# A change to a kernel

A Trainium2 kernel in raw Bass. Each change is traced through the code before it is run; then its result is given, and at the end why.

## The inputs

From the reference program:

~~~python
kernel_name = 'mk_cond_seq_d4_seqx_r4_9128f4'
~~~

The reference program's inputs, by name, type and shape:

~~~text
x: float32 [64, 64, 256]
cond_1024: float32 [64, 256]
fside_BxSx3_0: float32 [64, 64, 3]
L0_cond_W_mod: float32 [256, 1536]
L0_cond_b_mod: float32 [1536]
L0_cond_W_qkv: float32 [256, 3072]
L0_cond_W_out: float32 [1024, 256]
L0_cond_b_out: float32 [256]
L0_cond_W1: float32 [256, 1024]
L0_cond_b1: float32 [1024]
L0_cond_W2: float32 [1024, 256]
L0_cond_b2: float32 [256]
L1_cond_norm1_w: float32 [256]
L1_cond_qkv_w: float32 [768, 256]
L1_cond_q_norm_w: float32 [16]
L1_cond_k_norm_w: float32 [16]
L1_cond_proj_w: float32 [256, 256]
L1_cond_proj_b: float32 [256]
L1_cond_norm2_w: float32 [256]
L1_cond_w1: float32 [682, 256]
L1_cond_w3: float32 [682, 256]
L1_cond_w2: float32 [256, 682]
L1_cond_ada_w: float32 [1536, 256]
L1_cond_ada_b: float32 [1536]
L2_cond_in_proj_w: float32 [768, 256]
L2_cond_in_proj_b: float32 [768]
L2_cond_out_w: float32 [256, 256]
L2_cond_out_b: float32 [256]
L2_cond_mlp_w1: float32 [1024, 256]
L2_cond_mlp_b1: float32 [1024]
L2_cond_mlp_w2: float32 [256, 1024]
L2_cond_mlp_b2: float32 [256]
L2_cond_film_w: float32 [1536, 256]
L2_cond_film_b: float32 [1536]
L2_cond_tg_fc_w: float32 [1024, 256]
L2_cond_tg_fc_b: float32 [1024]
L2_cond_tg_out_w: float32 [256, 512]
L2_cond_tg_out_b: float32 [256]
L3_cond_ln_g: float32 [256]
L3_cond_ln_b: float32 [256]
L3_cond_W1: float32 [256, 256]
L3_cond_b1: float32 [256]
L3_cond_W2: float32 [256, 8192]
L3_cond_b2: float32 [8192]
~~~

## The kernel

This version passes the check below. Parts that the changes do not touch are left out, as marked.

~~~python
import numpy as np
import concourse.bass as bass
from concourse import mybir
from contextlib import ExitStack
F32 = mybir.dt.float32
F32R = mybir.dt.float32r
ACT = mybir.ActivationFunctionType
ALU = mybir.AluOpType
AXX = mybir.AxisListType.X
LN_EXP = "natural_log_exp_and_others"
P = 128
B, T, D = 64, 64, 256
# ... lines 13 to 17 left out
TL = CH // P
# ... lines 19 to 23 left out
MLP = 1024
SWI = 682
SWIP = 768
# ... lines 27 to 29 left out
SH_A, SC_A, G_A, SH_M, SC_M, G_M = range(6)
# ... lines 31 to 33 left out
    def at(self, n):
        return n + self.base
    def passed(self, n):
        self.base += n
def cond_stack_kernel(nc, io):
    ctx = ExitStack()
    with ctx:
# ... lines 41 to 59 left out
        BC = {"b_out0": 0, "b2_0": 2, "b_out1": 4, "b_out2": 6, "b2_2": 8, "b_tgo": 10, "b1_0": 12, "b1_2": 20, "zero": 28}
# ... lines 61 to 69 left out
        out_ready, out_taken, x_added = count("out_ready"), count("out_taken"), count("x_added")
        w_in, w_hi, w_lo, w_lp, w_lv = count("w_in"), count("w_hi"), count("w_lo"), count("w_lp"), count("w_lv")
        wt_in = [count(f"wt_in{i}") for i in range(3)]
        d_in = count("d_in")
# ... lines 74 to 80 left out
        a_ps, g_act, g_hi, g_lo, g_used, g_mul, g_act2 = [
            count(n) for n in ("a_ps", "g_act", "g_hi", "g_lo", "g_used", "g_mul", "g_act2")]
# ... lines 83 to 99 left out
        with nc.Block() as block:
            @block.sync
# ... lines 102 to 201 left out
            def at(self, c, n):
                return self.base[c] + n
# ... lines 204 to 336 left out
        def x_final(eng, c):
            eng.wait_ge(x_added.h, x_added.at(c + 1))
# ... lines 339 to 350 left out
        def residual_dve(dve, c, l, i_g, bcol, bank):
            dve.wait_ge(x_added.h, x_added.at(c))
            for m in range(DH):
                residual_half(c, l, m, i_g, bcol, bank)
        def residual_half(c, l, m, i_g, bcol, bank):
            nc.vector.scalar_tensor_tensor(
# ... lines 357 to 359 left out
                op0=ALU.add, op1=ALU.mult).then_inc(out_taken.h, 1)
        def residual_pool(pool, c):
            pool.wait_ge(out_taken.h, out_taken.at(2 * c + 2))
            nc.gpsimd.tensor_tensor(spare[:, 0:1], RT[:, 0, 0:1], RT[:, 1, 0:1], ALU.add).then_inc(spare_done.h, 1)
            pool.wait_ge(spare_done.h, spare_done.at(1))
            nc.gpsimd.tensor_tensor(X[:, :, tok(c)], X[:, :, tok(c)], RT[:], ALU.add).then_inc(x_added.h, 1)
# ... lines 366 to 389 left out
        def attention0(st, nxt):
            if True:
# ... lines 392 to 528 left out
                        if not (isinstance(gr, int) and gr < 2):
                            dve.wait_ge(o_ps.h, o_ps.at(2 * gr - 2))
                        for a, b in ((0, 0), (1, 0), (0, 1), (1, 1)):
                            last = nc.vector.tensor_copy(v_dst(jj, 1, a, b), v_src(1, a, b))
                        last.then_inc(vd_sb.h, 1)
                M_NORM, M_HH, M_HL = 2, 4, 6
                M_XH, M_MEAN, M_D, M_SQ, M_SQH = 3, 4, 5, 5, 6
                M_VAR = 1
                def steps(step, residual):
                    def body(c, p, more):
                        for j in range(2, PAIRS):
                            step(c, j, p, more)
                        for j in range(2):
                            step(c + 1, j, 1 - p, more, tail=True)
                        residual(c)
# ... lines 544 to 550 stand in the diff
                        mod_weights_half(sp, 0)
                        st.weights.load(sp, 0)
                        mod_weights_half(sp, 1)
                        x_chunk(sp, 1)
                        st.weights.load(sp, 1)
                        x_chunk(sp, 2)
                        sp.wait_ge(m_ps.h, m_ps.at(2))
                        mod_weights(sp, 1)
                        st.weights.load(sp, 2)
                        x_chunk(sp, 3)
                        sp.wait_ge(m_ps.h, m_ps.at(3))
                        mod_weights(sp, 2)
                        for c in range(4, NCH):
                            x_chunk(sp, c)
                        sp.wait_ge(k_ps.h, k_ps.at(NCH * PAIRS))
                        wt.load_all(sp)
                    @block.tensor
                    def _(pe):
# ... lines 569 to 594 left out
                        def step(c, j, p, more, tail=False, first=False):
# ... lines 596 to 648 left out
                            if not first:
                                jo = (j - 2) % PAIRS
                                pe.wait_ge(ot_hi.h, ot_hi.at(g - 1)); pe.wait_ge(ot_lo.h, ot_lo.at(g - 1))
                                if jo == 0:
                                    st.weights.ready(pe, st.weights.all())
                                    pe.wait_ge(out_taken.h, out_taken.at(2 * c))
# ... lines 655 to 657 left out
                                last.then_inc(out_ready.h, 1)
# ... lines 659 to 677 left out
                    @block.scalar
                    def _(act):
# ... lines 680 to 704 left out
                        def step(c, j, p, more, tail=False, first=False):
# ... lines 706 to 710 left out
                            if not first:
                                act.wait_ge(ot_ps.h, ot_ps.at(g - 1))
                                act.wait_ge(out_ready.h, out_ready.at(g - 2))
# ... lines 714 to 745 left out
                    @block.vector
                    def _(dve):
# ... lines 748 to 838 left out
                        def residual(c):
                            dve.wait_ge(out_ready.h, out_ready.at((c + 1) * PAIRS))
                            residual_dve(dve, c, 0, G_A, BC["b_out0"], O2)
# ... lines 842 to 850 left out
                    @block.gpsimd
# ... lines 852 to 880 left out
                for c in (q_ps, k_ps, q_sb, ka_sb, s_ready, s_max, s_sub, p_exp, p_sum, p_rec, pt_ps, pt_sb, o_ps, o_sb,
                          ot_ps, ot_hi, ot_lo, out_ready, v_ps):
                    c.passed(n)
                va_sb.passed(n // 2); vd_sb.passed(n // 2)
                out_taken.passed(2 * NCH); x_added.passed(NCH)
        def feed_forward_plan(tag, front, kind, n_m, ins1, in2, off_w1, off_w2, by_dve=()):
            st = Stage(front, None)
            n_in = len(ins1)
            size = DH * n_m * P * 4
            st.tag, st.kind, st.n_m = tag, kind, n_m
            W1 = st.W1 = [[place(f"W1{tag}_{a}{i}", [P, DH, n_m * P], off_w1 + (2 * a + i) * size, F32R) for i in range(2)] for a in range(n_in)]
            W2 = st.W2 = [place(f"W2{tag}_{i}", [P, n_m, D], off_w2 + i * n_m * D * 4, F32R) for i in range(2)]
            W1f = [place(f"W1{tag}_{a}f", [P, DH, n_m * P], off_w1 + (2 * a + 1) * size) for a in range(n_in)]
            W2f = place(f"W2{tag}_f", [P, n_m, D], off_w2 + n_m * D * 4)
            w2 = in2.rearrange("(m p) n -> p m n", p=P)
            step_w = 512 if (n_m * P) % 512 == 0 else 384
            groups = [[(ins1[a][k * P:(k + 1) * P, n:n + step_w], W1[a][0][:, k, n:n + step_w], W1[a][1][:, k, n:n + step_w], W1f[a][:, k, n:n + step_w])
                       for n in range(0, n_m * P, step_w) for a in range(n_in) for k in range(DH)],
                      [(w2[:, m:m + 2], W2[0][:, m:m + 2], W2[1][:, m:m + 2], W2f[:, m:m + 2]) for m in range(0, n_m, 2)]]
            st.weights = Weights(groups, by_dve)
# ... lines 901 to 906 stand in the diff
                gate = kind == "gate"
                h_free = lambda e, c: None if isinstance(c, int) and c < 2 else e.wait_ge(a_ps.h, a_ps.at(n_m * (c - 1)))
                MB, VBK = S2[:, 0, :], S2[:, 1, :]
                free_mean = lambda f, pe, c: pe.wait_ge(f_d.h, f.at(f_d, c))
                free_var = lambda f, pe, c: pe.wait_ge(f_v.h, f.at(f_v, c))
                fr.live_in(MB, VBK, free_mean, free_var, h_free, True, x_there)
                if nf:
                    nf.live_in(MB, VBK, free_mean, free_var, lambda e, c: h_free(e, c + NCH), True, x_final)
                work = Region(R + off_work, END)
                Gf = [work.take(f"Gf{tag}{i}", [P, CH]) for i in range(2)]
                gb = 4 if kind == "gelu" else 2
                Gh = [work.take(f"Gh{tag}{i}", [P, CH], F32R) for i in range(gb)]
                Gl = [work.take(f"Gl{tag}{i}", [P, CH], F32R) for i in range(gb)]
                if gate:
                    Gt = [work.take(f"Gt{tag}{i}", [P, CH]) for i in range(2)]
                lead = 3 if kind == "gelu" else 1
                def ups(m):
                    if m == 0:
                        return range(lead, lead + 2)
                    if kind == "gelu":
                        return () if m == 1 else (m + lead,)
                    return () if m == n_m - 2 else (m + 2,) if m < n_m - 2 else (n_m,)
                def up_bank(a, m):
                    return BK[m % 4] if kind == "gelu" else BK[2 * a + m % 2]
                def bias(a, m):
                    if kind == "gate":
                        return tgb[:, a * n_m + m:a * n_m + m + 1]
                    return bias_cols[:, bcol_in + m:bcol_in + m + 1]
                def at_m(f):
                    if not f.centred:
# ... lines 937 to 945 stand in the diff
                        if wt:
                            wt.load_all(sp)
                    @block.tensor
                    def _(pe):
                        def up(G, m, c, p, first):
                            if m == 0:
                                pe.wait_ge(f_hl.h, fr.at(f_hl, c + 1))
                            if not first:
                                if kind == "gelu":
                                    pe.wait_ge(g_act.h, g_act.at(G - 3))
                                else:
                                    pe.wait_ge(g_act.h, g_act.at((2 if gate else 1) * (G - 1)))
                                if kind == "swiglu":
                                    pe.wait_ge(g_mul.h, g_mul.at(G - 1))
                            for a in range(n_in):
# ... lines 961 to 968 left out
                        def body(c, p, more):
                            for m in range(n_m):
# ... lines 971 to 975 left out
                                        up(c * n_m + u, u - n_m, c + 1, 1 - p, False)
                                f, cc = early(fr, nf, c, more) if not gate else (None, None)
                                if f and m == n_m - 1:
                                    f.pe_var(pe, cc)
                                pe.wait_ge(g_lo.h, g_lo.at(g + 1))
                                if m == 0:
                                    pe.wait_ge(out_taken.h, out_taken.at(2 * c))
                                for mo in range(DH):
                                    last = split3(O2[:, mo, :], W2[0][:, m, mo * P:(mo + 1) * P], W2[1][:, m, mo * P:(mo + 1) * P],
                                                  Gh[m % gb][:], Gl[m % gb][:], m == 0, m == n_m - 1)
                                last.then_inc(g_used.h, 1)
                                if hyper:
                                    hyper.tensor(pe, c, m)
                                if f and m == at_m(f)[1]:
                                    f.pe_mean(pe, cc)
# ... lines 991 to 996 stand in the diff
                                act.wait_ge(a_ps.h, a_ps.at(g + 1))
                                act.wait_ge(g_lo.h, g_lo.at(g - 1))
                                src = up_bank(0, m)[:]
                                if kind == "swiglu":
                                    nc.scalar.activation(Gf[m % 2][:], src, ACT.Silu).then_inc(g_act.h, 1)
                                elif kind == "gelu":
                                    act.wait_ge(g_used.h, g_used.at(g - 3))
                                    nc.scalar.activation(Gf[m % 2][:], src, ACT.Gelu, bias=bias(0, m))
                                    nc.scalar.activation(Gh[m % 4][:], src, ACT.Gelu, bias=bias(0, m)).then_inc(g_act.h, 1)
                                else:
                                    nc.scalar.activation(Gf[m % 2][:], src, ACT.Gelu, bias=bias(0, m)).then_inc(g_act.h, 1)
                                if gate:
                                    nc.scalar.activation(Gt[m % 2][:], BK[2 + m % 2][:], ACT.Tanh, bias=bias(1, m)).then_inc(g_act.h, 1)
                                f, cc, pp = late(fr, nf, c, p, more)
                                if hyper:
                                    hyper.scalar(act, c, m)
                                if gate:
# ... lines 1014 to 1017 left out
                                    f.act_rstd(act, cc)
                                if f and f.norm and m == M_HH:
                                    f.act_hh(act, cc, pp)
                                elif f and m == M_HH:
                                    f.x_act(act, cc, pp)
                                f, cc = early(fr, nf, c, more)
                                if f:
                                    m_xh, _, _, m_sq, m_sqh = at_m(f)
                                    if m == m_xh and not f.whole(cc):
                                        f.act_xh(act, cc)
                                    if m == m_sq:
                                        f.act_square(act, cc)
                                    if m == m_sqh:
                                        f.act_sqh(act, cc)
                                if more == 1 and wt:
                                    wt.high(act, 1)
# ... lines 1034 to 1039 stand in the diff
                                dve.wait_ge(g_act.h, g_act.at(2 * g + 2))
                                nc.vector.tensor_tensor(gf, gf, Gt[m % 2][:], ALU.mult).then_inc(g_mul.h, 1)
                                dve.wait_ge(g_mul.h, g_mul.at(g + 1))
                            else:
                                dve.wait_ge(g_act.h, g_act.at(g + 1))
                            if kind == "swiglu":
                                nc.vector.tensor_tensor(gf, gf, BK[2 + m % 2][:], ALU.mult).then_inc(g_mul.h, 1)
                                dve.wait_ge(g_mul.h, g_mul.at(g + 1))
                            if kind != "gelu":
                                dve.wait_ge(g_used.h, g_used.at(g - 1))
                                nc.vector.tensor_copy(Gh[m % 2][:], gf).then_inc(g_hi.h, 1)
                                dve.wait_ge(g_hi.h, g_hi.at(g + 1))
                            nc.vector.tensor_tensor(Gl[m % gb][:], gf, Gh[m % gb][:].bitcast(F32), ALU.subtract).then_inc(g_lo.h, 1)
                        split_g(0, 0)
                        def body(c, p, more):
                            for m in range(n_m):
# ... lines 1056 to 1059 left out
                                if hyper:
                                    hyper.vector(dve, c, m)
                                if gate:
# ... lines 1063 to 1074 left out
                                if f and m == at_m(f)[2]:
                                    f.dve_d(dve, cc)
                            if not gate:
                                f, cc = early(fr, nf, c, more)
                                if f:
                                    f.dve_v(dve, cc)
                            if more:
                                split_g((c + 1) * n_m, 0)
                            dve.wait_ge(g_used.h, g_used.at((c + 1) * n_m))
                            if gate:
                                for mo in range(DH):
                                    nc.vector.scalar_tensor_tensor(out=X[:, mo, tok(c)], in0=O2[:, mo, :], scalar=bias_cols[:, bcol_out + mo:bcol_out + mo + 1],
                                                                   in1=X[:, mo, tok(c)], op0=ALU.add, op1=ALU.add).then_inc(out_taken.h, 1)
                            else:
                                residual_dve(dve, c, l, G_M, bcol_out, O2)
# ... lines 1090 to 1095 stand in the diff
                            full = f and f.centred and not f.whole(cc)
                            if full:
                                f.pool_xs(pool, cc)
                            if lf and lf.norm:
                                lf.pool_h(pool, lc, lp)
                            if more == 1 and wt:
                                wt.low(pool, 3)
                            if full:
                                f.pool_xl(pool, cc)
                            if f:
                                f.pool_ss(pool, cc)
                                f.pool_sql(pool, cc)
                            if c:
                                residual_pool(pool, c - 1)
                            if more == 1 and wt:
# ... lines 1111 to 1114 left out
                        if not gate:
                            chunks(body)
                if not gate:
                    x_added.passed(NCH)
                n = NCH * n_m
                for c in (a_ps, g_lo, g_used):
                    c.passed(n)
                if kind != "gelu":
                    g_hi.passed(n)
                g_act.passed(2 * n if gate else n)
                if kind != "gelu":
                    g_mul.passed(n)
                out_taken.passed(2 * NCH)
# ... lines 1128 to 1182 left out
        def attention12(st, nxt, l):
            if True:
# ... lines 1185 to 1307 left out
                    pool.wait_ge(rc.h, rc.at(tt))
                    nc.gpsimd.tensor_tensor(av, qv, cs, ALU.mult).then_inc(ra.h, 1)
                    for o, a, s_ in halves:
                        nc.gpsimd.tensor_tensor(o, a, s_, ALU.mult).then_inc(rb.h, 1)
                    pool.wait_ge(ra.h, ra.at(tt + 1))
                    pool.wait_ge(rb.h, rb.at(len(halves) * (tt + 1)))
                    nc.gpsimd.tensor_tensor(qv, av, bv, ALU.add).then_inc(rc.h, 1)
                def ahead(t, more, tail, n):
                    return more >= 1 if tail else t + n < TL or more >= 1
                def steps(step):
                    def body(c, p, more):
                        for t in range(1, TL):
                            step(c, t, p, more)
                        step(c + 1, 0, 1 - p, more, tail=True)
                    for c in range(NCH):
# ... lines 1323 to 1331 stand in the diff
                    @block.tensor
                    def _(pe):
                        st.weights.ready(pe, st.weights.all())
                        pe.wait_ge(d_in.h, d_in.at(n_d))
                        def qk_t(pe, tt, t):
                            pe.wait_ge(rc.h, rc.at(tt + 1))
                            if not (isinstance(tt, int) and tt < 2):
                                pe.wait_ge(pt_sb.h, pt_sb.at(2 * tt - 3))
                            for g in range(4):
                                last = nc.tensor.transpose(TR_T4[:, g * P:(g + 1) * P], QN[t % 2][:, 8 * g:8 * g + 8].rearrange("p h d -> p (h d)"), ident[:])
                            last.then_inc(t4_ps.h, 1)
                        def weights_t(pe, tt, t, followed):
                            pe.wait_ge(p_exp.h, p_exp.at(tt + 1))
                            for i, bank in enumerate((TR_PA, TR_PB)):
                                if i == 0:
# ... lines 1347 to 1375 left out
                        def project(tt, t):
                            pe.wait_ge(ot_hi.h, ot_hi.at(tt + 1))
                            pe.wait_ge(out_taken.h, out_taken.at(2 * tt))
# ... lines 1379 to 1381 left out
                            last.then_inc(out_ready.h, 1)
                        def step(c, t, p, more, tail=False, first=False):
# ... lines 1384 to 1400 left out
                            prev = (t - 1) % TL
                            if not first:
                                weights_t(pe, tt - 1, prev, more or not tail)
                            if t == 1 and f.centred:
                                pe.wait_ge(out_taken.h, out_taken.at(2 * (tt - 2)))
                                f.pe_mean(pe, cc)
                            if t == 3:
                                pe.wait_ge(out_taken.h, out_taken.at(2 * (tt - 2)))
                                f.pe_var(pe, cc)
                            if ahead(t, more, tail, 1):
                                qk_t(pe, tt + 1, (t + 1) % TL)
                            if past(tt, 2):
                                out_t(pe, tt - 2)
                            if ahead(t, more, tail, 2):
                                pe_v(pe, tt + 2, (t + 2) % TL, c + (t + 2) // TL, (p + (t + 2) // TL) % 2, False)
                            if not first:
                                weigh(pe, tt - 1, prev)
                            if past(tt, 2):
                                if t == 1 and f.centred:
                                    pe.wait_ge(f_d.h, f.at(f_d, cc + 1))
                                if t == 3:
                                    pe.wait_ge(f_v.h, f.at(f_v, cc + 1))
                                project(tt - 2, t)
                        for t in range(2):
# ... lines 1425 to 1436 stand in the diff
                            act.wait_ge(ot_ps.h, ot_ps.at(tt + 1))
                            act.wait_ge(out_ready.h, out_ready.at(tt - 1))
                            nc.scalar.activation(OS[t % 2][:], TR_TO[:, 0:2 * P].rearrange("p (g q) -> p g q", g=2), ACT.Copy).then_inc(ot_hi.h, 1)
                        def q_t(tt, t):
                            act.wait_ge(t4_ps.h, t4_ps.at(tt + 1))
                            act.wait_ge(s_ready.h, s_ready.at(tt - 1))
                            nc.scalar.activation(QT[t % 2][:], TR_T4[:, 0:2 * P].rearrange("p (g q) -> p g q", g=2), ACT.Copy).then_inc(q_sb.h, 1)
                            src = TR_T4[:, 2 * P:4 * P].rearrange("p (gb k) -> p gb k", k=T)
                            kb = KB[t % 2][:].rearrange("p g b h k -> p (g b) h k")
                            nc.scalar.activation(kb[:, :, 2], src, ACT.Copy, scale=hmask4[:, 2:3])
                            nc.scalar.activation(kb[:, :, 3], src, ACT.Copy, scale=hmask4[:, 3:4]).then_inc(ka_sb.h, 1)
                        def step(c, t, p, more, tail=False, first=False):
                            tt = c * TL + t
                            prev = (t - 1) % TL
                            if ahead(t, more, tail, 2):
# ... lines 1452 to 1476 left out
                                f.act_sqh(act, cc)
                            if t == 3 and more:
                                f.act_rstd(act, cc)
                            if tail and more:
                                f.act_hh(act, cc, 1 - p)
                            if more < 2 and not first:
                                wt.high(act, 2)
                        for t in range(2):
                            act_square(act, t)
                            act_v(act, t, t)
                            act_root(act, t)
                        q_t(0, 0)
                        fr.act_rstd(act, 1)
                        step(0, 0, 0, 2, first=True)
                        steps(step)
# ... lines 1492 to 1497 stand in the diff
                            dve.wait_ge(ka_sb.h, ka_sb.at(tt + 1))
                            dve.wait_ge(s_ready.h, s_ready.at(tt - 1))
                            src = TR_T4[:, 2 * P:4 * P].rearrange("p (gb k) -> p gb k", k=T)
                            nc.vector.tensor_tensor(KB[t % 2][:].rearrange("p g b h k -> p (g b) h k")[:, :, 0:2], src.unsqueeze(2).to_broadcast([P, 4, 2, T]),
                                                    hmask4[:, 0:2].unsqueeze(1).unsqueeze(3).to_broadcast([P, 4, 2, T]), ALU.mult).then_inc(kd_sb.h, 1)
# ... lines 1503 to 1509 stand in the diff
                                    out=RTs[p][:, m, t * P:(t + 1) * P].rearrange("p (b k) -> p b k", k=T), in0=PJ[:, m].rearrange("p (b k) -> p b k", k=T),
                                    scalar=bias_cols[:, BC[f"b_out{l}"] + m:BC[f"b_out{l}"] + m + 1],
                                    in1=MOD[l][:, G_A, m, bass.ds(tt * n, n)].unsqueeze(2).to_broadcast([P, n, T]),
                                    op0=ALU.add, op1=ALU.mult).then_inc(out_taken.h, 1)
                        def step(c, t, p, more, tail=False, first=False):
                            tt = c * TL + t
                            if past(tt, 3):
                                back = int(t < 3)
                                residual(tt - 3, (t - 3) % TL, c - back, (p - back) % 2)
                            if ahead(t, more, tail, 2):
                                dve_sum(dve, tt + 2)
                            if more or not tail:
                                dve.wait_ge(s_ready.h, s_ready.at(tt + 1))
                                sv = SB_[:].rearrange("p g (h k) -> p (g h) k", k=T)
                                nc.vector.tensor_reduce(mx[:, t % 2], sv, AXX, ALU.max).then_inc(s_max.h, 1)
# ... lines 1525 to 1545 left out
                                dve.wait_ge(p_rec.h, p_rec.at(tt))
                                dve.wait_ge(ot_ps.h, ot_ps.at(tt - 1))
                                nc.vector.tensor_tensor(OT[:], ov[:, :, 0:DH1], rs[:].unsqueeze(2).to_broadcast([P, H, DH1]), ALU.mult).then_inc(o_sb.h, 1)
                            if t == 3 and more:
                                f.dve_norm(dve, cc)
                            if t == 1 and lead:
                                lf.dve_hl(dve, lc, lp)
                        for t in range(2):
                            dve_sum(dve, t)
                            dve_v(dve, t, t)
                            dve_qk(dve, t, t)
                        spread_k(0, 0)
                        step(0, 0, 0, 2, first=True)
                        fr.dve_norm(dve, 1)
                        steps(step)
                        for tt in (NT - 2, NT - 1):
# ... lines 1562 to 1567 stand in the diff
                        for t in range(2):
                            pool_rope(pool, t, t)
                        def add(c, p):
                            pool.wait_ge(out_taken.h, out_taken.at(2 * TL * (c + 1)))
                            nc.gpsimd.tensor_tensor(X[:, :, tok(c)], X[:, :, tok(c)], RTs[p][:], ALU.add).then_inc(x_added.h, 1)
                        def step(c, t, p, more, tail=False, first=False):
                            tt = c * TL + t
                            if ahead(t, more, tail, 2):
                                pool_rope(pool, tt + 2, (t + 2) % TL)
                            f, cc = early(fr, nf, c - 1 if tail else c, more)
                            if first:
                                fr.pool_h(pool, 1, 1)
                            if tail and more:
                                f.pool_hl(pool, cc, 1 - p)
                            if (t == 1 or tail and not more) and past(tt, 2 * TL):
                                add(c - 2, p)
# ... lines 1584 to 1605 left out
                out_ready.passed(NT); out_taken.passed(2 * NT); x_added.passed(NCH)
        class Hyper:
# ... lines 1608 to 1761 left out
                    sp.dma_start(B3[:, a], io["scrB"][a].rearrange("b (r d) -> (b r) d", r=RANK).rearrange("(g q) d -> q g d", q=P)).then_inc(d_in.h, 16)
                sp.dma_start(bmask[:], io["bmask"]).then_inc(d_in.h, 16)
            st.loads = loads
            return st
        def low_rank(st):
            HB = CB // 2
            HT = HB * T
            if True:
                A3, B3, bmask = st.A3, st.B3, st.bmask
                work = Region(R, R + 57344)
                bm4 = work.take("bm4", [P, HB])
                Y = [[work.take(f"Y{s}{i}", [P, HT]) for i in range(2)] for s in range(2)]
                G3 = [work.take(f"G3_{i}", [P, DH, CH]) for i in range(2)]
                XO = [work.take(f"XO_{i}", [P, DH, CH]) for i in range(2)]
                YB = [[BK[0], BK[1]], [BK[2], BK[3]]]
# ... lines 1777 to 1783 stand in the diff
                            sp.wait_ge(x_added.h, x_added.at(2 * c + 2))
                            sp.dma_start(outT[:, :, c * CH:(c + 1) * CH], XO[c % 2][:]).then_inc(out_st[c % 2].h, 16)
                        sp.wait_ge(out_st[0].h, out_st[0].at(8 * NCH))
# ... lines 1787 to 1792 stand in the diff
                                pe.wait_ge((p_sum, p_rec)[s].h, (p_sum, p_rec)[s].at(c - 1))
                            for k in range(DH):
                                for z in range(2):
                                    rows = 64 * (c % 2) + 32 * z
                                    a = (c * CB + z * HB) * RANK
                                    tok = c * CH + z * HT
                                    last = nc.tensor.matmul(YB[s][c % 2][rows:rows + 32, 0:HT], A3[:, s, k, a:a + 32],
                                                            X[:, k, tok:tok + HT] if s == 0 else G3[c % 2][:, k, z * HT:(z + 1) * HT],
                                                            start=(k == 0), stop=(k == DH - 1))
                            last.then_inc((q_ps, k_ps)[s].h, 1)
                        def up(s, c):
                            pe.wait_ge((p_sum, p_rec)[s].h, (p_sum, p_rec)[s].at(c + 1))
                            bank = (S2, O2)[s]
                            for m in range(DH):
                                for z in range(2):
                                    rows = slice(64 * (c % 2) + 32 * z, 64 * (c % 2) + 32 * z + 32)
                                    last = nc.tensor.matmul(bank[:, z, m * HT:(m + 1) * HT], B3[rows, s, c // 2, m * P:(m + 1) * P],
                                                            Y[s][c % 2][rows, :], start=True, stop=True)
                            last.then_inc((s_ready, o_ps)[s].h, 1)
                        down(0, 0)
                        up(0, 0)
                        for c in range(NCH):
                            if c + 1 < NCH:
                                down(0, c + 1)
                            pe.wait_ge(g_act.h, g_act.at(2 * c + 2))
                            down(1, c)
                            if c + 1 < NCH:
                                up(0, c + 1)
                            if c >= 1:
                                pe.wait_ge(x_added.h, x_added.at(2 * c))
# ... lines 1823 to 1828 stand in the diff
                            act.wait_ge(s_ready.h, s_ready.at(c + 1))
                            for z in range(2):
                                nc.scalar.activation(G3[c % 2][:, :, z * HT:(z + 1) * HT], S2[:, z, :].rearrange("p (m n) -> p m n", m=DH),
# ... lines 1832 to 1837 stand in the diff
                            dve.wait_ge(w_hi.h, w_hi.at(i - 1))
                            nc.vector.tensor_tensor(bm4[:], bm4[:], bmask[:, 4 * i:4 * i + 4], ALU.add).then_inc(w_hi.h, 1)
                        dve.wait_ge(w_hi.h, w_hi.at(3))
                        def mask(s, c):
                            dve.wait_ge((q_ps, k_ps)[s].h, (q_ps, k_ps)[s].at(c + 1))
                            if c >= 2:
                                dve.wait_ge((s_ready, o_ps)[s].h, (s_ready, o_ps)[s].at(c - 1))
                            nc.vector.tensor_tensor(Y[s][c % 2][half(c), :].rearrange("p (b t) -> p b t", t=T),
                                                    YB[s][c % 2][half(c), 0:HT].rearrange("p (b t) -> p b t", t=T),
                                                    bm4[half(c), :].unsqueeze(2).to_broadcast([64, HB, T]), ALU.mult).then_inc((p_sum, p_rec)[s].h, 1)
                        mask(0, 0)
                        for c in range(NCH):
                            if c + 1 < NCH:
                                mask(0, c + 1)
                            mask(1, c)
                            if c >= 2:
                                dve.wait_ge(out_st[c % 2].h, out_st[c % 2].at(16 * (c // 2)))
                            dve.wait_ge(o_ps.h, o_ps.at(c + 1))
                            for z in range(2):
                                tok = c * CH + z * HT
                                nc.vector.tensor_tensor(XO[c % 2][:, :, z * HT:(z + 1) * HT], O2[:, z, :].rearrange("p (m n) -> p m n", m=DH),
                                                        X[:, :, tok:tok + HT], ALU.add).then_inc(x_added.h, 1)
        s_a0 = attention0_plan()
        s_b0 = feed_forward_plan("b0", Front(0, SH_M, SC_M, True, 1e-5, whole_mean=True), "gelu", MLP // P, [io["l0_w1"]], io["l0_w2"],
                                 R, R + 16384, by_dve=range(0, 8, 2))
        s_a1 = attention12_plan(1)
        s_b1 = feed_forward_plan("b1", Front(1, SH_M, SC_M, False, 1e-6), "swiglu", SWIP // P, [io["l1_w1"], io["l1_w3"]], io["l1_w2"],
                                 R + 83456, R + 43008)
        s_a2 = attention12_plan(2)
        s_b2 = feed_forward_plan("b2", Front(2, SH_M, SC_M, True, 1e-6, whole_mean=True), "gelu", MLP // P, [io["l2_w1"]], io["l2_w2"],
                                 R + 83456, R + 99840)
# ... lines 1869 to 1882 stand in the diff
    a = {k: np.asarray(v) for k, v in a.items()}
    f = np.float32
    def cols(v):
        return v.reshape(-1, P).T
    def heads_apart(w, dh):
        return w.reshape(w.shape[0], PAIRS, 2, dh).transpose(0, 2, 1, 3).reshape(w.shape[0], -1)
    in1 = a["L1_cond_qkv_w"].T
    in2 = a["L2_cond_in_proj_w"].T
    b_in2 = a["L2_cond_in_proj_b"]
    def padded(w, axis):
        pad = [(0, 0), (0, 0)]
        pad[axis] = (0, SWIP - SWI)
        return np.pad(w, pad)
    inv = (f(1.0) / (f(10000.0) ** (np.arange(0, DH1, 2, dtype=f) / f(DH1)))).astype(f)
    ang = (np.arange(T, dtype=f)[:, None] * inv[None, :]).astype(f).astype(np.float64)
# ... lines 1898 to 1936 left out
    io = {k: nc.dram_tensor(k + "_dram", v.shape, F32, kind="ExternalInput").ap() for k, v in arrays.items()}
    io["out"] = nc.dram_tensor("out_dram", (D, N), F32, kind="ExternalOutput").ap()
    io["scrA"] = nc.dram_tensor("scrA_dram", (2, P, DH, B * RANK), F32, kind="Internal").ap()
    io["scrB"] = nc.dram_tensor("scrB_dram", (2, B, D * RANK), F32, kind="Internal").ap()
# ... lines 1941 to 1944 left out
~~~

## The check

Each version is built for the chip and then run in the instruction-level simulator with its race detector on. The run must end, and the outputs must be finite and agree with the reference within bounds. A version can fail by a data race, a semaphore race, a deadlock, NaN or inf, wrong values, a read of memory that it has not written, or a refusal by the build. The simulator fills memory that was never written with NaN and refuses most reads of bytes that still belong to an earlier tile.

## Change 1, to the kernel above

~~~diff
--- before.py
+++ after.py
@@ -544,7 +544,7 @@
                     return body
                 def nxt(c, j, p):
                     return (c, j + 1, p) if j < PAIRS - 1 else (c + 1, 0, 1 - p)
-                with nc.Block() as block:
+                if True:
                     @block.sync
                     def _(sp):
                         x_chunk(sp, 0)
@@ -901,6 +901,7 @@
             return st
         def feed_forward(st, nxt, l, bcol_in, bcol_out, off_work, hyper=None):
             if True:
+                prev = out_ready if st.kind != "gate" else g_used
                 kind, n_m, tag, W1, W2 = st.kind, st.n_m, st.tag, st.W1, st.W2
                 n_in = len(W1)
                 fr, nf, wt = st.front, nxt.front, nxt.weights
@@ -937,9 +938,11 @@
                         return None, None, None, 3, 4
                     return (None, 2, 3, 4, 5) if n_m == 8 else (None, 1, 2, 3, 4)
                 M_RSTD, M_NEWTON, M_NORM, M_HH, M_HL = (1, 1, 1, 4, 4) if n_m == 8 else (0, 1, 1, 3, 3)
-                with nc.Block() as block:
+                if True:
                     @block.sync
                     def _(sp):
+                        sp.wait_ge(out_taken.h, out_taken.at(0)); sp.wait_ge(x_added.h, x_added.at(0))
+                        sp.wait_ge(prev.h, prev.at(0))
                         if hyper:
                             hyper.sync(sp)
                         nxt.loads(sp)
@@ -991,6 +994,7 @@
                         chunks(body)
                     @block.scalar
                     def _(act):
+                        act.wait_ge(prev.h, prev.at(0))
                         def body(c, p, more):
                             for m in range(n_m):
                                 g = c * n_m + m
@@ -1034,6 +1038,7 @@
                         chunks(body)
                     @block.vector
                     def _(dve):
+                        dve.wait_ge(prev.h, prev.at(0))
                         def split_g(g, m):
                             gf = Gf[m % 2][:]
                             if gate:
@@ -1090,6 +1095,7 @@
                         chunks(body)
                     @block.gpsimd
                     def _(pool):
+                        pool.wait_ge(prev.h, prev.at(0))
                         def body(c, p, more):
                             f, cc = early(fr, nf, c, more)
                             lf, lc, lp = late(fr, nf, c, p, more)
@@ -1323,9 +1329,11 @@
                         body(c, c % 2, 2 if c < NCH - 2 else NCH - 1 - c)
                 def past(tt, n):
                     return not isinstance(tt, int) or tt >= n
-                with nc.Block() as block:
+                if True:
                     @block.sync
                     def _(sp):
+                        sp.wait_ge(out_taken.h, out_taken.at(0)); sp.wait_ge(x_added.h, x_added.at(0))
+                        sp.wait_ge(g_used.h, g_used.at(0))
                         nxt.loads(sp)
                         wt.load_all(sp)
                         sp.wait_ge(d_in.h, d_in.at(n_d))
@@ -1425,12 +1433,14 @@
                             pe_proj(pe, t, t, 0, 0, t == 0)
                             pe_v(pe, t, t, 0, 0, t == 0)
                         qk_t(pe, 0, 0)
+                        pe.wait_ge(out_taken.h, out_taken.at(0))
                         step(0, 0, 0, 2, first=True)
                         steps(step)
                         out_t(pe, NT - 1)
                         project(NT - 1, 1)
                     @block.scalar
                     def _(act):
+                        act.wait_ge(g_used.h, g_used.at(0))
                         nc.scalar.preload_act_table_set(LN_EXP)
                         act.wait_ge(step_p.h, step_p.at(2 * TL))
                         def oh(tt, t):
@@ -1492,6 +1502,7 @@
                         oh(NT - 1, 1)
                     @block.vector
                     def _(dve):
+                        dve.wait_ge(g_used.h, g_used.at(0))
                         dve.wait_ge(step_p.h, step_p.at(2 * TL))
                         dve.wait_ge(d_in.h, d_in.at(n_d))
                         def spread_k(tt, t):
@@ -1503,7 +1514,7 @@
                         def residual(tt, t, c, p):
                             dve.wait_ge(out_ready.h, out_ready.at(tt + 1))
                             if t == 0:
-                                dve.wait_ge(x_added.h, x_added.at(c - 1))
+                                dve.wait_ge(x_added.h, x_added.at(max(c - 1, 0)))
                             n = P // T
                             for m in range(DH):
                                 nc.vector.scalar_tensor_tensor(
@@ -1562,6 +1573,7 @@
                             residual(tt, tt % TL, NCH - 1, 1)
                     @block.gpsimd
                     def _(pool):
+                        pool.wait_ge(g_used.h, g_used.at(0))
                         pool.wait_ge(d_in.h, d_in.at(n_d))
                         if l == 1:
                             pool.wait_ge(tw_in.h, tw_in.at(6))
@@ -1777,7 +1789,7 @@
                 outT = io["out"].rearrange("(k p) n -> p k n", p=P)
                 def half(c):
                     return slice(64 * (c % 2), 64 * (c % 2) + 64)
-                with nc.Block() as block:
+                if True:
                     @block.sync
                     def _(sp):
                         for c in range(NCH):
@@ -1787,6 +1799,7 @@
                         sp.wait_ge(out_st[1].h, out_st[1].at(8 * NCH))
                     @block.tensor
                     def _(pe):
+                        pe.wait_ge(out_taken.h, out_taken.at(0))
                         pe.wait_ge(d_in.h, d_in.at(80))
                         def down(s, c):
                             if c >= 2:
@@ -1823,6 +1836,7 @@
                             up(1, c)
                     @block.scalar
                     def _(act):
+                        act.wait_ge(g_used.h, g_used.at(0))
                         for c in range(NCH):
                             if c >= 2:
                                 act.wait_ge(k_ps.h, k_ps.at(c - 1))
@@ -1832,6 +1846,7 @@
                                                      ACT.Gelu).then_inc(g_act.h, 1)
                     @block.vector
                     def _(dve):
+                        dve.wait_ge(g_used.h, g_used.at(0))
                         dve.wait_ge(d_in.h, d_in.at(80))
                         nc.vector.tensor_tensor(bm4[:], bmask[:, 0:4], bmask[:, 4:8], ALU.add).then_inc(w_hi.h, 1)
                         for i in range(2, 4):
@@ -1869,14 +1884,15 @@
         s_c2 = feed_forward_plan("c2", Front(2, SH_M, SC_M, False, 0.0, norm=False), "gate", 4, [io["l2_tv"], io["l2_tg"]], io["l2_to"],
                                  R + 32768, R + 49152)
         s_lr = low_rank_plan()
-        attention0(s_a0, s_b0)
-        feed_forward(s_b0, s_a1, 0, BC["b1_0"], BC["b2_0"], 32768)
-        attention12(s_a1, s_b1, 1)
-        feed_forward(s_b1, s_a2, 1, None, BC["zero"], 0)
-        attention12(s_a2, s_b2, 2)
-        feed_forward(s_b2, s_c2, 2, BC["b1_2"], BC["b2_2"], 0)
-        feed_forward(s_c2, s_lr, 2, None, BC["b_tgo"], 0, hyper=Hyper())
-        low_rank(s_lr)
+        with nc.Block() as block:
+            attention0(s_a0, s_b0)
+            feed_forward(s_b0, s_a1, 0, BC["b1_0"], BC["b2_0"], 32768)
+            attention12(s_a1, s_b1, 1)
+            feed_forward(s_b1, s_a2, 1, None, BC["zero"], 0)
+            attention12(s_a2, s_b2, 2)
+            feed_forward(s_b2, s_c2, 2, BC["b1_2"], BC["b2_2"], 0)
+            feed_forward(s_c2, s_lr, 2, None, BC["b_tgo"], 0, hyper=Hyper())
+            low_rank(s_lr)
 def kernel(**a):
     import concourse.bacc as bacc
     from concourse.bass_utils import run_bass_kernel_spmd
~~~

### Trace

1. Hunks in order.
- attention0: its own `nc.Block()` goes.
- feed_forward: `prev` is `out_ready`, or `g_used` for the gate stage. The Block goes. SP waits `out_taken`, `x_added` and `prev` at 0; scalar, vector and gpsimd wait `prev.at(0)`; tensor gets nothing.
- attention12: the Block goes. SP waits `out_taken`, `x_added`, `g_used`; scalar, vector and gpsimd wait `g_used`; tensor waits `out_taken.at(0)` after `qk_t(pe, 0, 0)`; `residual` uses `max(c - 1, 0)`.
- low_rank: the Block goes. Tensor waits `out_taken`; scalar and vector wait `g_used`.
- Driver: one Block holds all eight stages.

2. What does `at(0)` mean? `at` returns `n + self.base`, and `passed` raises the base by the stage's total. So `at(0)` in a stage is the final count of all earlier stages. This needs bodies traced at their decorators, ahead of the later `passed` calls; the Block's own code is not printed. Python scoping closes: `block` is a variable of the enclosing kernel function and is bound before the stage functions are called.

3. Sizes. low_rank uses `bmask[:, 0:4]` plus `4:8`, and 32 rows per half, so HB=4, CB=8, CH=512, NCH=8, TL=4, NT=32. Chunks run from 0 to 7.

4. attention0 to b0. Could scalar overwrite attention buffers with `Gf` at R+32768? It waits for every `out_ready`, incremented on the projection matmul. The projection waited `ot_hi` and `ot_lo`, which follow the softmax chain. Vector and gpsimd have the same wait. Scratch in R is covered on the printed chain.

5. Tensor in b0 has no new wait. `up` writes BK[0..2] for the first three u. Tensor's own last attention projection waited for `ot_hi`/`ot_lo`, so the transposed output was consumed. O2 is still being read by vector in `residual_dve`; before m=0 writes O2 there is `pe.wait_ge(out_taken.h, out_taken.at(2 * c))`, at c=0 equal to `out_taken.at(0)`. That line closes the O2 bank conflict. At c=1 it is `at(2)`, at c=7 `at(14)`.

6. RT reuse. Vector writes RT for chunk 0 of b0 while gpsimd may still add chunk 7 of attention0. `residual_dve` starts with `x_added.at(c)`; at c=0 this is the old total. The write is ordered.

7. attention12 has two RTs. At tt=3, `residual(0, 0, 0, p)` formerly waited `at(-1)`, one short of the old total. With `max(c - 1, 0)` it waits `at(0)`; for c=1 also `at(0)`; for c=7 `at(6)`. The RTs of an earlier stage cannot be overwritten during its last add.

8. b0 to attention1 on tensor. `pe_proj`, `pe_v` and `qk_t` run ahead of the `out_taken` wait. b0's last matmul waited the last `g_lo`, which follows scalar's read of BK through `g_act`, so BK is free. O2 is held until `out_taken.at(0)`. The bank map of TR_T4 and the projections is left out, so an early write to O2 there can be neither shown nor excluded. `project` later waits `out_taken.at(2 * tt)`.

9. attention1 to b1 (swiglu). The first `up` uses BK[0..3]. Tensor's `project(NT - 1, 1)` waited `ot_hi.at(NT)`, so scalar has read TR_TO. PJ may still be read for tokens 30 and 31; `pe_mean` in attention waits `out_taken`, which hints that PJ shares a stats bank there. PJ's bank is not printed. If it is in O2, step 5's line covers it.

10. SP. In b0, `nxt.loads` and `wt.load_all` overwrite regions of the stage before. `out_taken.at(0)` gives tensor and vector done, `x_added.at(0)` gives gpsimd's adds done, and `prev` gives the projections done. In attention12 the third wait is `g_used`, again the preceding stage's final count. Deadlock? The loads feed the next stage, and the waits name only the preceding one, so no cycle forms in the printed lines.

11. X across stages. Which stage's reads of X need the last adds? `fr.live_in(..., x_there)` has an unprinted `x_there`. In b0, `out_ready` final implies `out_taken.at(14)` relative to attention0, hence `x_added` up to 6, so chunks 0 to 5 are ordered on every engine at entry. Chunk 7 is read late, after vector's c=0 residual waited `x_added.at(0)` and after scalar waited later `g_lo` values. Ordered transitively.

12. The gate stage adds nothing to `x_added` and vector writes X itself. Entry: `g_used.at(0)` covers adds 0 to 5. Tensor's `out_taken.at(0)` implies `residual_dve(7)`, which waited `x_added.at(7)`, so chunk 6 is ordered. Chunk 7 needs the eighth add. Only SP waits for that in the printed gate code: `sp.wait_ge(x_added.h, x_added.at(0))`. SP then issues `hyper.sync` and `nxt.loads`. Scalar's `x_act` on chunk 7 and vector's update of chunk 7 are ordered if `x_there` waits or if hyper's engines consume a DMA issued after that wait. Both sets of lines are left out, so this remains the weakest place, not a shown race.

13. c2 to low_rank. Tensor reads X after `out_taken.at(0)`, the end of gate's 16 vector updates. Vector reads X only after `o_ps`, which follows tensor's wait. `bm4`, Y and G3 overlay Gf, Gh, Gl and Gt in R; `g_used.at(0)` means tensor has read Gh and Gl, and those follow the reads of Gf and Gt. Tensor's O2 write in `up(1, 0)` follows the same `out_taken`.

14. Shared counters. `x_added` goes from gpsimd (b2) to vector (low_rank). SP waited the b2 total before issuing the low-rank loads, and vector waits `d_in.at(80)` first, so the increments are ordered. `g_act` stays scalar's. low_rank's `w_hi` increments by vector follow use of all earlier weights through `g_used`.

15. Scalar entry in attention12: `preload_act_table_set` after `g_used.at(0)`, on its own queue after its own activations. ScalarE's queue is strict FIFO according to the Trainium skill's PSUM page, so the table does not change before earlier activations are issued.

16. Weighing. The printed handovers each have a line: O2 by `out_taken.at(2 * c)`, RT by `x_added.at(0)` and the `max`, scratch by `prev`/`g_used`, loads by SP's three waits. The riskiest access is the gate stage's use of X chunk 7, held on the printed lines only through SP's `x_added.at(0)`; next come the unprinted PSUM aliases in attention12. If one is open, the result would be a data race. The forecast is a pass, with that reservation.

Verdict before the run: it passes the check (chance of passing: 66 in 100).

### Result

The version passed the check.

## Why change 1 passed

A near version failed with a data race:

~~~text
RaceCondition: Single-core race (core 0)
WRITE(WNa1_213) without proper synchronization with prior op READ(Q0_1_262) which is PE instruction #4485, but this WRITE is only synchronized with PE instructions through #4462. The current op is SDMA packets on HWDGE queue of SP (qSPDynamicHW) engines 0,1,2,3,4,5,6,7,8,9,10,11,12,13,14,15 (#50 on engine 0).
Prior Instruction I-6158 :  PE Matmult out=[dt.float32@S2_set:[[1024, 64], [1, 64]]] in=[dt.float32@KT0_1_264_set:[[512, 64], [1, 64]], dt.float32@Q0_1_262_set:[[512, 64], [1, 64]]] start_tensor_calc=True stop_tensor_calc=True tile_size=(64, 64) tile_position=(0, 0) 
[cut]
~~~

From that version to this one (the hunks that bear on the fault; 12 others are left out):

~~~diff
--- before.py
+++ after.py
@@ -902,4 +902,5 @@
         def feed_forward(st, nxt, l, bcol_in, bcol_out, off_work, hyper=None):
             if True:
+                prev = out_ready if st.kind != "gate" else g_used
                 kind, n_m, tag, W1, W2 = st.kind, st.n_m, st.tag, st.W1, st.W2
                 n_in = len(W1)
@@ -941,4 +942,6 @@
                     @block.sync
                     def _(sp):
+                        sp.wait_ge(out_taken.h, out_taken.at(0)); sp.wait_ge(x_added.h, x_added.at(0))
+                        sp.wait_ge(prev.h, prev.at(0))
                         if hyper:
                             hyper.sync(sp)
~~~

Merging the Blocks removes what kept one stage's loads behind the previous stage's compute. The most exposed access is SP's, since SP has little to wait for and runs ahead.

The near version had one Block but no entry waits. Its message names an SP DMA write to `WNa1_213`, not ordered after a PE matmul #4485 that reads `Q0_1_262` and `KT0_1_264` into S2. That is likely an attention0 score matmul, whose operand `Q0_1_262` is overwritten by the loads for attention1 (`nxt.loads(sp)` or `wt.load_all(sp)`) in the first `feed_forward`. The placements are not printed. SP's last printed compute wait in attention0 is `k_ps.at(NCH * PAIRS)`, which covers K projections but not later score matmuls. That fits PE being synchronized only through #4462.

Here SP first waits `out_taken.at(0)`, `x_added.at(0)` and `prev.at(0)`, with `prev = out_ready`. `at(0)` is the earlier stages' full total. `out_ready` is incremented on the projection matmuls. The Trainium skill's PSUM page says MATMULs complete in program order, so waiting for its final value puts the DMA behind every earlier score read. `out_taken.at(0)` implies the same, because `residual` first waits `out_ready.at((c + 1) * PAIRS)`. The rule is in the message: a write must be synchronized with the prior read of those bytes.

On a chip. No chip run of this version is shown, and a pass in the simulator leaves that open.

The trace in hindsight. The forecast was right, and step 10 decided it: SP's three waits stand before loads that overwrite the previous stage's regions. The near version's race is that very handover, though step 16 ranked X chunk 7 as riskiest.

Step 9 is false twice. "PJ may still be read for tokens 30 and 31": `project(31)` waits `out_taken.at(62)`, 31 tiles of two increments, so only tile 31 may be pending. "The first `up` uses BK[0..3]": `BK[2 * a + m % 2]` at m=0 gives BK[0] and BK[2].

Steps 8, 9, 11 and 12 rested on left-out lines (bank map, PJ's bank, `x_there`, hyper). The pass shows the checker found no race there. It does not show which line orders X chunk 7.

To carry over. When per-stage Blocks are merged into one, check the queue that issues the next stage's loads first: its loads must be ordered behind the last reads of the bytes they overwrite, and a count from midway, such as `k_ps`, is enough only where it covers those reads.
